# A change to a kernel

A Trainium2 kernel in raw Bass. Each change is traced through the code before it is run; then its result is given, and at the end why.

## The inputs

The reference program's inputs, by name, type and shape:

~~~text
L0_attn_x: float32 [16, 512, 128]
L0_attn_M_init: float32 [128, 128]
L0_attn_eta_w: float32 [128]
L0_attn_eta_b: float32 [1]
L0_attn_alpha_w: float32 [128]
L0_attn_alpha_b: float32 [1]
L0_attn_gate_w: float32 [128]
L0_attn_gate_b: float32 [1]
L0_attn_vg_w1: float32 [128, 128]
L0_attn_vg_w2: float32 [128, 128]
L0_ffn_Wq: float32 [128, 128]
L0_ffn_bq: float32 [128]
L0_ffn_Wk: float32 [128, 128]
L0_ffn_bk: float32 [128]
L0_ffn_Wv: float32 [128, 128]
L0_ffn_bv: float32 [128]
L0_ffn_Wo: float32 [128, 128]
L0_ffn_bo: float32 [128]
L0_ffn_router_w: float32 [128, 1]
L0_ffn_router_b: float32 [1]
L0_ffn_W1: float32 [4, 128, 512]
L0_ffn_b1: float32 [4, 512]
L0_ffn_W2: float32 [4, 512, 128]
L0_ffn_b2: float32 [4, 128]
L0_ffn_ln1_g: float32 [128]
L0_ffn_ln1_b: float32 [128]
L0_ffn_ln2_g: float32 [128]
L0_ffn_ln2_b: float32 [128]
~~~

## The kernel

This version passes the check below. Parts that the changes do not touch are left out, as marked.

~~~python
from collections import namedtuple
from contextlib import ExitStack
import concourse.bass as bass
from concourse import mybir
F32 = mybir.dt.float32
BF16 = mybir.dt.bfloat16
I32 = mybir.dt.int32
ACT = mybir.ActivationFunctionType
ALU = mybir.AluOpType
AX = mybir.AxisListType
P = 128
EPS = 1e-5
# ... lines 13 to 20 left out
def memory_program(nc, io, x_tok, vg_t, ident, ones, later_loads):
    B, S, D = io.x.shape
# ... lines 23 to 28 left out
    G = 2
    GB = B // G
# ... lines 31 to 34 left out
    with ExitStack() as ctx:
        def sb(name, shape, dt=F32):
            return ctx.enter_context(nc.sbuf_tensor(name, shape, dt))
        def sem(name):
            return ctx.enter_context(nc.semaphore(name))
# ... lines 40 to 47 left out
        with ExitStack() as c2:
            def sb2(name, shape, dt=F32):
                return c2.enter_context(nc.sbuf_tensor(name, shape, dt))
            def sem2(name):
                return c2.enter_context(nc.semaphore(name))
# ... lines 53 to 86 left out
            rstd_done = sem2("rstd_done")
# ... lines 88 to 106 left out
            block = c2.enter_context(nc.Block())
# ... lines 108 to 111 left out
            @block.sync
# ... lines 113 to 116 left out
            @block.scalar
            def _(act):
# ... lines 119 to 127 left out
                def spread(b, r):
                    act.wait_ge(t_done, b + 1)
                    at = slice(b, b + 1) if b.__class__ is int else bass.ds(b, 1)
                    act.activation(xhat[:, at, :, 0:CH], ps_t[:, r, :].rearrange("p (a c t) -> p a c t", a=1, t=CH),
# ... lines 132 to 150 left out
            @block.gpsimd
            def _(pool):
# ... lines 153 to 169 left out
                for q in range(QUARTERS):
                    at = quarter(q)
                    pool.wait_ge(vareps_done, q + 1)
                    pool.tensor_tensor(rstd[:, at], vareps[:, at], neghalf[:, at], ALU.pow).then_inc(rstd_done, 1)
                    pool.wait_ge(rstd_done, q + 1)
                    pool.tensor_tensor(sumsq[:, 0, at], meanvar[:, at, 1], rstd[:, at], ALU.mult).then_inc(sumsq_step, 1)
                    pool.wait_ge(sumsq_step, 3 * q + 1)
                    pool.tensor_tensor(sumsq[:, 1, at], sumsq[:, 0, at], rstd[:, at], ALU.mult).then_inc(sumsq_step, 1)
                    pool.wait_ge(sumsq_step, 3 * q + 2)
                    pool.tensor_scalar(sumsq[:, 2, at], sumsq[:, 1, at], float(D), 1e-10, ALU.mult, ALU.max)\
                        .then_inc(sumsq_step, 1)
                    pool.wait_ge(sumsq_step, 3 * q + 3)
                    pool.tensor_tensor(kinv[:, at], sumsq[:, 2, at], neghalf[:, at], ALU.pow).then_inc(kinv_done, 1)
                    halves = halfmask[:].rearrange("p (a h) -> p a h", a=1).broadcast_to([P, TQ, HALVES])
                    pool.wait_ge(kinv_done, q + 1)
                    pool.tensor_tensor(key_w[:, at, 0, :], kinv[:, at].rearrange("p (i a) -> p i a", a=1)
                                       .broadcast_to([P, TQ, HALVES]), halves, ALU.mult).then_inc(key_w_done, 1)
                    pool.wait_ge(key_w_done, 2 * q + 1)
                    pool.tensor_tensor(key_w[:, at, 1, :], halves, key_w[:, at, 0, :], ALU.subtract).then_inc(key_w_done, 1)
            @block.tensor
# ... lines 190 to 234 left out
            @block.vector
            def _(dve):
# ... lines 237 to 246 left out
                def normalise(q):
                    dve.wait_ge(rstd_done, q + 1)
# ... lines 249 to 269 left out
                for part in range(2):
                    at = slice(part * B // 4, (part + 1) * B // 4)
                    dve.wait_ge(sig_done, (part + 1) * B // 4)
                    dve.tensor_reduce(sig_sum[:, at], sig[:, at].rearrange("p m (c t) -> p m c t", t=CH), AX.X, ALU.add)\
# ... lines 274 to 293 left out
        with ExitStack() as c3:
            def sb3(name, shape, dt=F32):
                return c3.enter_context(nc.sbuf_tensor(name, shape, dt))
            def sems(name):
                return [c3.enter_context(nc.semaphore(f"{name}{g}")) for g in range(G)]
# ... lines 299 to 311 left out
            scale = sb3("scale", [P, G, GB])
# ... lines 313 to 325 left out
            block = c3.enter_context(nc.Block())
# ... lines 327 to 334 left out
            def at(c):
                return slice(c, c + 1) if c.__class__ is int else bass.ds(c, 1)
            @block.tensor
            def _(pe):
                pe.wait_ge(start_done, 2)
                def body(c, first, last):
                    for g in range(G):
                        if not first:
                            pe.wait_ge(mt_done[g], c * GB)
                        for b in range(GB):
                            mm = pe.matmul(ps_y[g][:, b // HB, (b % HB) * CW:(b % HB + 1) * CW], mt[:, g * GB + b, :],
                                           xhat[:, g * GB + b, at(c), :], start=True, stop=True)
# ... lines 347 to 376 left out
            @block.scalar
# ... lines 378 to 393 left out
            @block.gpsimd
            def _(pool):
                pool.memset(half[:], 0.5).then_inc(start_done, 1)
                def body(c, first, last):
# ... lines 398 to 401 left out
                    for g in range(G):
                        if last:
                            continue
                        if not first:
                            pool.wait_ge(scale_done[g], c)
                            pool.tensor_tensor(keep[:, g:g + 1], coef_keep[:, at(c), g * GB:(g + 1) * GB], scale[:, g:g + 1],
# ... lines 408 to 418 left out
            @block.vector
            def _(dve):
# ... lines 421 to 423 left out
                def body(c, first, last):
# ... lines 425 to 428 left out
                    for g in range(G):
                        if not first:
# ... lines 431 to 435 left out
                            dve.tensor_scalar(scale[:, g], norm_inv[:, g], 30.0, 1.0, ALU.mult, ALU.min)\
# ... lines 437 to 443 left out
                        else:
                            dve.wait_ge(scale_done[g], c)
                            s = scale[:, g].rearrange("p (k b a) -> p k b a", k=2, a=1)
# ... lines 447 to 449 left out
                    def error(g):
# ... lines 451 to 454 left out
                        dve.wait_ge(err_done[g], c + 1)
                        dve.tensor_tensor(err_s[:, g:g + 1], err[:, g:g + 1], coef_err[:, at(c), g * GB:(g + 1) * GB],
                                          ALU.mult).then_inc(errs_done[g], 1)
                        dve.wait_ge(errs_done[g], c + 1)
                        dve.tensor_tensor(diag[:, g], ident[:].rearrange("p (a d) -> p a d", a=1).broadcast_to([P, GB, D]),
                                          err_s[:, g].rearrange("p (b a) -> p b a", a=1).broadcast_to([P, GB, D]),
                                          ALU.mult).then_inc(diag_done[g], 1)
                    def outputs(g):
                        dve.wait_ge(v_mm[g], c + 1)
                        dve.wait_ge(y_done[g], c + 1)
                        dve.tensor_tensor(vg_t[:, g * GB:(g + 1) * GB, bass.ds(c * CH, CH)],
                                          ps_v[g][:].rearrange("p (b t) -> p b t", t=CH), y[:, g], ALU.add)\
                           .then_inc(v_done[g], 1)
                    def update(g):
                        dve.wait_ge(mta_done[g], c + 1)
                        if not first:
                            dve.wait_ge(ssq_done[g], c * GB)
                        for b in range(GB):
                            if b % HB == 0:
                                dve.wait_ge(spread_mm[g], c * 2 + (b // HB + 1))
                            dve.scalar_tensor_tensor(
                                out=mt[:, g * GB + b, :], in0=ps_y[g][:, b // HB, (b % HB) * D:(b % HB + 1) * D],
                                scalar=key[:, g * GB + b, at(c)], in1=mta[:, g * GB + b, :],
                                op0=ALU.mult, op1=ALU.add).then_inc(mt_done[g], 1)
                    if not last:
                        for g in range(G):
                            dve.wait_ge(h_done[g], c + 1)
                            dve.tensor_reduce(hsum[:, g], hid[:, g].rearrange("p (b t) -> p b t", t=CH), AX.X, ALU.add)\
                               .then_inc(hsum_done[g], 1)
                        error(0)
                        error(1)
                    outputs(0)
                    if not last:
                        update(0)
                        update(1)
                    outputs(1)
                steps(nc.vector, body)
def attention_program(nc, io, x_tok, vg_t, ident, ones, rows_dram, SEG, row_w, count, passed_by, loaded):
    B, S, D = io.x.shape
    H = 16
    HD = D // H
    SCALE = HD ** -0.5
    T = S // P
    PAIRS = H // 2
    LOADS = 12
    QUADS = H // 4
    TERMS = 6
    HROWS = TERMS * HD
    PROWS = 2 * HROWS
    SHIFTS = 3
    KROWS = PROWS + 2 * SHIFTS
    Q_PARTS = (0, 0, 1, 0, 1, 2)
    K_PARTS = (1, 0, 0, 2, 1, 0)
    SLOTS = 32
    UNITS = 64
# ... lines 510 to 518 stand in the diff
        return 0 <= i + d < B
    def uses_before(i, name):
        order = [n for n, _, _ in MISC]
        if i.__class__ is int:
            n = sum(valid(k, d) for k in range(FIRST, i) for _, _, d in MISC)
            return n + sum(valid(i, d) for _, _, d in MISC[:order.index(name)])
        return i * len(MISC) + (uses_before(LOOP_FROM, MISC[0][0]) + order.index(name) - LOOP_FROM * len(MISC))
    def used(i, name):
        if i.__class__ is int and not valid(i, [d for n, _, d in MISC if n == name][0]):
            return 0
        return uses_before(i, name) + 1
    def slot_of(name):
        return [s for n, s, _ in MISC if n == name][0]
    def wait(engine, semaphore, value):
        if value.__class__ is not int or value > 0:
            engine.wait_ge(semaphore, value)
            if engine.engine == mybir.EngineType.SP:
                engine.sem_inc(sp_passed, 1)
    def steps(engine, body):
        for i in range(FIRST, LOOP_FROM):
            body(i, i % 2)
        with engine.Fori(0, (LOOP_TO - LOOP_FROM) // 2) as n:
            for r in range(2):
                body(n * 2 + (LOOP_FROM + r), r)
        for i in range(LOOP_TO, LAST + 1):
            body(i, i % 2)
    def on(i, d):
        return i.__class__ is not int or valid(i, d)
    sp_passed, pool_passed, _ = passed_by
    with ExitStack() as ctx:
        def sb(name, shape, dt=F32):
            return ctx.enter_context(nc.sbuf_tensor("a_" + name, shape, dt))
        def sem(name):
            return ctx.enter_context(nc.semaphore("a_" + name))
        wq, wk, wv, wo, bqk, rows_b, router_b, w_in = loaded
        vg_now = sb("vg_seq", [P, S])
        stats = sb("stats", [P, T, 6])
        mv = sb("mv", [P, T, 2])
        vareps = sb("vareps", [P, T])
        rstd = sb("rstd", [P, T])
        neghalf = sb("neghalf", [P, T])
        z = sb("z", [P, T, D])
        z_t = sb("z_t", [P, S])
        qk = sb("qk", [P, 2, S])
        parts = sb("parts", [P, 3, 2, S], BF16)
        qs = [sb(f"qs{r}", [P, PAIRS, S], BF16) for r in range(2)]
        ks = [sb(f"ks{r}", [P, H, S], BF16) for r in range(2)]
        v_c = [sb(f"v_c{r}", [P, T, D]) for r in range(2)]
        vaug = [sb(f"vaug{r}", [P, T, H, VW]) for r in range(2)]
        mx = sb("mx", [P, 2, H // 2 * T])
        mparts = sb("mparts", [H // 2 * T, 2, SHIFTS, P], BF16)
        mrest = sb("mrest", [H // 2 * T, P])
        minus = sb("minus", [SHIFTS, S], BF16)
        prob = sb("prob", [P, RING, 4, S])
        o_t = sb("o_t", [P, 2, S])
        rden = sb("rden", [P, T, 4])
# ... lines 575 to 593 left out
        ps_s = ctx.enter_context(nc.psum_tensor("ps_s", [P, 2, 2, S], F32))
# ... lines 595 to 599 left out
        misc_full = sem("misc_full")
# ... lines 601 to 605 left out
        rstd_done = sem("rstd_done")
        z_done = sem("z_done")
        zb_done = sem("zb_done")
# ... lines 609 to 621 left out
        qk_mm = sem("qk_mm")
        exp_done = sem("exp_done")
        pv_mm = sem("pv_mm")
# ... lines 625 to 629 left out
        rstd2_done = sem("rstd2_done")
# ... lines 631 to 635 left out
        keys_done = sem("keys_done")
# ... lines 637 to 641 left out
        block = ctx.enter_context(nc.Block())
# ... lines 643 to 657 left out
        @block.sync
        def _(sp):
# ... lines 660 to 687 left out
            def body(i, r):
# ... lines 689 to 691 left out
                if on(i, 1):
                    wait(sp, spilled, SPILLS * (i + 2))
                    wait(sp, qk_mm, i * SLOTS)
# ... lines 695 to 704 left out
                if on(i, 2):
                    wait(sp, qk_mm, i * SLOTS + SLOTS // 2)
# ... lines 707 to 711 left out
        @block.tensor
        def _(pe):
            pe.wait_ge(w_in, 16 * LOADS)
            pe.wait_ge(consts, CONSTS)
            pe.wait_ge(kconst, 64)
            def misc(i, r, name):
                wait(pe, misc_free, uses_before(i, name))
                tiles = [slice(t * P, (t + 1) * P) for t in range(T)]
                if name == "vg":
                    wait(pe, vg_copied, i + 3)
                    for t in tiles:
                        mm = pe.transpose(ps_m[:, t], vg_now[:, t], ident[:])
                elif name == "z":
                    wait(pe, z_done, T * (i + 3))
                    for n, t in enumerate(tiles):
                        mm = pe.transpose(ps_m[:, t], z[:, n, :], ident[:])
                elif name in "qkv":
                    if name == "v":
                        for t in tiles:
                            mm = pe.matmul(ps_m[:, t], z_t[:, t], wv[:], start=True, stop=True)
                    else:
                        mm = pe.matmul(ps_m[:], (wq if name == "q" else wk)[:], z_t[:], start=True, stop=True)
                elif name[:2] == "mx":
                    half = int(name[2])
                    wait(pe, max_done, UNITS * (i + 1) if half else UNITS * (i + 1) + UNITS // 2)
                    mm = pe.transpose(ps_m[0:H // 2 * T, 0:P], mx[:, half, :], ident[:])
                elif name[0] == "o":
                    g = int(name[1])
                    wait(pe, o_done, QUADS * (i - 1) + g + 1 if g == 3 else QUADS * i + g + 1)
                    for t in tiles:
                        mm = pe.transpose(ps_m[:, t], o_t[:, g % 2, t], ident[:])
                elif name == "at":
                    for n, t in enumerate(tiles):
                        mm = pe.transpose(ps_m[:, t], attn[:, n].rearrange("p h d -> p (h d)"), ident[:])
                elif name == "wo":
                    for t in tiles:
                        mm = pe.matmul(ps_m[:, t], a_t[:, t], wo[:], start=True, stop=True)
                elif name == "rk":
                    wait(pe, hot_done, i)
                    ahead = hot[:].rearrange("p t e -> p (t e)")
                    for k in range(T + 1):
                        mm = pe.matmul(ps_m[:, 0:(T + 1) * E], (ones if k else lower)[:],
                                       ahead[:, (T - k) * E:(2 * T + 1 - k) * E], start=(k == 0), stop=(k == T))
                mm.then_inc(misc_full, 1)
            def maxima_of(i, r, n):
                h, qt = n // T, n % T
                wait(pe, max_done, UNITS * (i + 1) + n - 1)
                pe.matmul(ps_x[:, n % 2, :], qs[1 - r][0:PROWS, h // 2, qt * P:(qt + 1) * P],
                          ks[1 - r][0:PROWS, h, :], start=True, stop=True).then_inc(mx_mm, 1)
            def values(b, r, v):
                g, kt = v // T, v % T
                wait(pe, exp_done, b * SLOTS + 2 * v + 2)
                if kt == 0:
                    wait(pe, o_done, QUADS * b + g)
                if v == 0:
                    wait(pe, vaug_done, b + 1)
                for j in range(4):
                    mm = pe.matmul(ps_o[32 * j:32 * j + VW, :], vaug[r][:, kt, 4 * g + j, :], prob[:, v % RING, j, :],
                                   start=(kt == 0), stop=(kt == T - 1))
# ... lines 771 to 779 stand in the diff
                        if s == SLOTS // 2:
                            wait(pe, st1_in, STACKS * (i + 2))
                        maxima_of(i, r, 2 * s)
                    if on(i, 0):
                        pair, kt = 2 * (s // 8) + s % 2, (s // 2) % T
                        if s == 0:
                            wait(pe, sh0_in, SHIFTED * (i + 1))
                        if s == SLOTS // 2:
                            wait(pe, sh1_in, SHIFTED * (i + 1))
                        wait(pe, exp_done, i * SLOTS + s - 1)
                        for hh in range(2):
                            mm = pe.matmul(ps_s[:, s % 2, hh, :], ks[r][0:KROWS, 2 * pair + hh, kt * P:(kt + 1) * P],
                                           qs[r][0:KROWS, pair, :], start=True, stop=True)
                        mm.then_inc(qk_mm, 1)
                    if on(i, 1):
                        maxima_of(i, r, 2 * s + 1)
                    if s % 2 == 0:
                        if s < 4 and on(i, -1):
# ... lines 798 to 809 stand in the diff
                    if s == slot_of("at") and on(i, -1):
                        act.wait_ge(misc_full, used(i, "at"))
                        act.activation(a_t[:], ps_m[:], ACT.Copy).then_inc(misc_free, 1)
                    for n, name in enumerate("qk"):
                        if s == slot_of(name) and on(i, 2):
                            act.wait_ge(misc_full, used(i, name))
                            if n == 0:
                                wait(act, split_step, 2 * (i + 2))
                            act.activation(qk[:, n, :], ps_m[:], ACT.Identity, bias=bqk[:, n:n + 1]).then_inc(qk_done, 1)
                            if n == 0:
                                wait(act, spilled, SPILLS * (i + 2))
                            act.activation(parts[:, 0, n, :], ps_m[:], ACT.Identity, bias=bqk[:, n:n + 1])\
                               .then_inc(misc_free, 1)
# ... lines 823 to 834 stand in the diff
                            act.wait_ge(pv_mm, b * (SLOTS // 2) + 4 * g + 4)
                            wait(act, misc_full, (used(i - 1, "o2"), used(i, "o3"), used(i, "o0"), used(i - 1, "o1"))[g])
                            act.activation(o_t[:, g % 2, :], ps_o[:], ACT.Copy).then_inc(o_done, 1)
            steps(nc.scalar, body)
        @block.gpsimd
        def _(pool):
            pool.memset(neghalf[:], -0.5).then_inc(consts, 1)
            pool.memset(minus[:], -1.0).then_inc(consts, 1)
            pool.memset(hot[:], 0.0).then_inc(consts, 1)
            pool.memset(vaug[0][:], 0.0).then_inc(consts, 1)
            pool.memset(vaug[1][:], 0.0).then_inc(consts, 1)
            pool.memset(lower[:], 1.0).then_inc(consts, 1)
            pool.memset(row[:], 0.0).then_inc(consts, 1)
            pool.iota(e_iota[:], [[0, T], [1, E]], base=0, channel_multiplier=0, allow_small_or_imprecise_dtypes=True)\
                .then_inc(consts, 1)
            pool.iota(count[:], [[SEG, E]], base=0, channel_multiplier=0, allow_small_or_imprecise_dtypes=True)\
                .then_inc(consts, 1)
            pool.iota(number[:], [[P, T]], base=0, channel_multiplier=1, allow_small_or_imprecise_dtypes=True)\
                .then_inc(consts, 1)
            pool.wait_ge(consts, 12)
            pool.affine_select(out=lower[:], in_=lower[:], compare_op=ALU.is_gt, fill=0.0, base=0,
                               pattern=[[1, P]], channel_multiplier=-1).then_inc(consts, 1)
            for r in range(2):
                last = pool.memset(vaug[r][:, :, :, HD:HD + 1], 1.0)
            last.then_inc(consts, 1)
            pool.wait_ge(w_in, 16 * LOADS)
            def passed():
                pool.sem_inc(pool_passed, 1)
            def body(i, r):
                if on(i, 2):
                    wait(pool, misc_full, used(i - 1, "vg"))
                    passed()
                    pool.tensor_copy(vg_now[:].rearrange("p (a s) -> p a s", a=1), vg_t[:, seq(i + 2), :]).then_inc(vg_copied, 1)
                if on(i, 1):
                    wait(pool, misc_free, used(i - 1, "v"))
                    wait(pool, pv_mm, i * (SLOTS // 2))
                    passed()
                    pool.tensor_copy(vaug[1 - r][:, :, :, 0:HD],
                                     v_c[1 - r][:].rearrange("p t (h d) -> p t h d", d=HD)).then_inc(vaug_done, 1)
                if on(i, 2):
                    wait(pool, vareps_done, i + 3)
                    passed()
                    pool.tensor_tensor(rstd[:], vareps[:], neghalf[:], ALU.pow).then_inc(rstd_done, 1)
                    wait(pool, z_done, T * (i + 3))
                    wait(pool, vg_copied, i + 3)
                    passed()
                    pool.tensor_tensor(vg_t[:, seq(i + 2), :].rearrange("p a (t d) -> p (a t) d", d=D), z[:],
                                       bcast_rows(bo), ALU.add).then_inc(zb_done, 1)
                if on(i, -1):
                    wait(pool, vareps2_done, i)
                    passed()
                    pool.tensor_tensor(rstd2[:], vareps2[:], neghalf[:], ALU.pow).then_inc(rstd2_done, 1)
                if on(i, 2):
                    b = i + 2
                    flat = [parts[:, n].rearrange("p s t -> p (s t)") for n in range(3)]
                    left = qk[:].rearrange("p s t -> p (s t)")
                    pool.wait_ge(qk_done, 2 * b + 2)
                    passed()
                    pool.wait_ge(misc_free, used(i, "k"))
                    passed()
                    pool.tensor_tensor(left, left, flat[0], ALU.subtract).then_inc(split_step, 1)
                    pool.wait_ge(middle_done, b + 1)
                    passed()
                    pool.tensor_tensor(flat[2], left, flat[1], ALU.subtract).then_inc(split_step, 1)
                if on(i, -1):
                    wait(pool, tnorm_done, T * i)
                    passed()
                    pool.tensor_tensor(tnorm[:], tnorm[:], bcast_rows(ln_g), ALU.mult).then_inc(x2_step, 1)
                    wait(pool, scattered, 16 * T * (i - 1))
                    pool.wait_ge(x2_step, 2 * i - 1)
                    passed()
                    pool.tensor_tensor(row[:, :, 0:D], tnorm[:], bcast_rows(ln_b), ALU.add).then_inc(x2_step, 1)
                    pool.tensor_copy(row[:, :, D:2 * D], x_tok[:, tokens(i - 1), :]).then_inc(res_done, 1)
                    pool.tensor_copy(row[:, :, 2 * D], number[:]).then_inc(res_done, 1)
                    pool.wait_ge(res_done, 2 * i)
                    passed()
                    pool.tensor_scalar(number[:], number[:], float(S), 0.0, ALU.add, ALU.add).then_inc(x2_done, 1)
                    pool.wait_ge(x2_step, 2 * i)
                    passed()
                    pool.tensor_tensor(tnorm[:], row[:, :, 0:D], bcast_rows(rw), ALU.mult).then_inc(kprod_done, 1)
                if on(i, -1):
                    pool.wait_ge(pos_done, i)
                    pool.wait_ge(x2_done, i)
                    passed()
                    for t in range(T):
                        pool.indirect_dma_start(rows_dram, bass.IndirectOffsetOnAxis(ap=pos_i[:, t:t + 1], axis=0),
# ... lines 921 to 927 stand in the diff
            dve.wait_ge(w_in, 16 * LOADS)
            dve.wait_ge(consts, CONSTS)
            def split_maxima(b, half, r, use):
                n = 2 * b + half
                rows = slice(0, H // 2 * T)
                dve.wait_ge(misc_full, use)
                wait(dve, (sh0_in, sh1_in)[half], SHIFTED * b)
                dve.tensor_copy(mparts[:, half, 0, :], ps_m[rows, 0:P]).then_inc(msplit_step, 1)
                dve.wait_ge(msplit_step, 3 * n + 1)
                dve.tensor_tensor(mrest[:], ps_m[rows, 0:P], mparts[:, half, 0, :], ALU.subtract).then_inc(misc_free, 1)
                dve.wait_ge(misc_free, use)
                dve.tensor_copy(mparts[:, half, 1, :], mrest[:]).then_inc(msplit_step, 1)
                dve.wait_ge(msplit_step, 3 * n + 2)
                dve.tensor_tensor(mparts[:, half, 2, :], mrest[:], mparts[:, half, 1, :], ALU.subtract)\
                   .then_inc(msplit_step, 1)
            def normalise_quad(b, g, use):
                dve.wait_ge(misc_full, use)
                sums = ps_m[:].rearrange("p (t j c) -> p t j c", t=T, c=VW)
                dve.reciprocal(rden[:].rearrange("p t (j a) -> p t j a", a=1), sums[:, :, :, HD:HD + 1]).then_inc(rden_done, 1)
                dve.wait_ge(rden_done, QUADS * b + g + 1)
                dve.tensor_tensor(attn[:, :, 4 * g:4 * g + 4, :], sums[:, :, :, 0:HD],
                                  rden[:].rearrange("p t (j a) -> p t j a", a=1).broadcast_to([P, T, 4, HD]),
# ... lines 950 to 1010 stand in the diff
                        dve.wait_ge(route_step, n + 1)
                        dve.tensor_scalar(route[:, 1, :], route[:, 0, :], router_b[:, 0:1], None, ALU.add)\
                           .then_inc(route_step, 1)
                        dve.wait_ge(route_step, n + 2)
                        dve.tensor_copy(route_i[:, 0, :], route[:, 1, :]).then_inc(route_step, 1)
                        dve.wait_ge(route_step, n + 3)
                        dve.tensor_tensor(route[:, 2, :], route_i[:, 0, :], route[:, 1, :], ALU.is_gt).then_inc(route_step, 1)
# ... lines 1018 to 1031 stand in the diff
                        dve.tensor_tensor(place[:], ranks[:, 0:T, :], count[:].rearrange("p (a e) -> p a e", a=1)
                                          .broadcast_to([P, T, E]), ALU.add).then_inc(place_step, 1)
                        dve.wait_ge(place_step, 3 * i - 2)
                        dve.tensor_tensor(count[:], count[:], ranks[:, T, :], ALU.add).then_inc(misc_free, 1)
                        dve.wait_ge(misc_free, used(i, "rk"))
                        dve.tensor_tensor(place[:], place[:], hot[:, T:2 * T, :], ALU.mult).then_inc(place_step, 1)
                        dve.wait_ge(place_step, 3 * i - 1)
# ... lines 1039 to 1053 stand in the diff
                        for n in (2 * s, 2 * s + 1):
                            h, qt = n // T, n % T
                            half = h // (H // 2)
                            col = (h % 2 * (PAIRS // 2) + h // 2 % (PAIRS // 2)) * T + qt
                            if n == 0:
                                wait(dve, misc_full, used(i - 1, "mx0"))
                            if n == UNITS // 2:
                                wait(dve, misc_full, used(i, "mx1"))
                            dve.wait_ge(mx_mm, UNITS * (i + 1) + n + 1)
                            dve.tensor_reduce(mx[:, half, col:col + 1], ps_x[:, n % 2, :], AX.X, ALU.max)\
                               .then_inc(max_done, 1)
            steps(nc.vector, body)
def experts_program(nc, io, ident, rows_dram, seg, row_w, block_w, count, passed_by, out):
    B, S, D = io.x.shape
    E, _, F = io.W1.shape
    N = B * S
    NB = N // block_w + E - 1
    T = block_w // P
    FT = F // P
    RING = 3
    LOOPS = (NB - RING - 1) // RING
    assert NB == RING * (LOOPS + 1) + 1
    sp_passed, pool_passed, dve_passed = passed_by
    with ExitStack() as ctx:
        def sb(name, shape, dt=F32):
            return ctx.enter_context(nc.sbuf_tensor("e_" + name, shape, dt))
        def sem(name):
            return ctx.enter_context(nc.semaphore("e_" + name))
        padding = sb("padding", [P, T, row_w])
        numbers = sb("numbers", [P, T])
        seg_start = sb("seg_start", [P, E])
        block_no = sb("block_no", [P, NB])
        filled = sb("filled", [P, E])
        blocks_i = sb("blocks_i", [P, 3, E], I32)
        count_i = sb("count_i", [P, E], I32)
        n_blocks = sb("n_blocks", [P, E])
        ends = sb("ends", [P, E])
        passed_e = sb("passed_e", [P, NB, E])
        expert = sb("expert", [P, NB])
        first = sb("first", [P, NB])
        table = sb("table", [P, 2, NB], I32)
        work = sb("work", [P, 3, NB])
        neghalf = sb("neghalf", [P, T])
        ln_gb = sb("ln_gb", [P, 2, D])
        rows = [sb(f"rows{r}", [P, T, row_w]) for r in range(RING)]
        w1 = [sb(f"w1{r}", [P, F]) for r in range(RING)]
        w2 = [sb(f"w2{r}", [P, FT, D]) for r in range(RING)]
        biases_all = sb("biases_all", [P, E, FT + 1])
        biases = [sb(f"biases{r}", [P, 1, FT + 1]) for r in range(RING)]
        x_t = [sb(f"x_t{r}", [P, block_w]) for r in range(RING)]
        hid = [sb(f"hid{r}", [P, FT, block_w]) for r in range(RING)]
        y_t = [sb(f"y_t{r}", [P, block_w]) for r in range(RING)]
        r_in = sb("r_in", [P, T, D])
        stats = sb("stats", [P, T, 6])
        mv = sb("mv", [P, T, 2])
# ... lines 1109 to 1111 left out
        ids = [sb(f"ids{r}", [P, T], I32) for r in range(RING)]
        result = [sb(f"result{r}", [P, T, D]) for r in range(RING)]
# ... lines 1114 to 1122 left out
        rows_in = [sem(f"rows_in{r}") for r in range(RING)]
        weights_in = [sem(f"weights_in{r}") for r in range(RING)]
# ... lines 1125 to 1135 left out
        rstd_done = sem("rstd_done")
# ... lines 1137 to 1140 left out
        sent = [sem(f"sent{r}") for r in range(RING)]
        block = ctx.enter_context(nc.Block())
        def wait(engine, semaphore, value):
            if value.__class__ is not int or value > 0:
                engine.wait_ge(semaphore, value)
        def blocks(engine, body):
            for j in range(RING):
                body(j, j, 0)
            with engine.Fori(0, LOOPS) as n:
                for r in range(RING):
                    body(n * RING + (RING + r), r, n + 1)
# ... lines 1152 to 1154 left out
        @block.gpsimd
        def _(pool):
# ... lines 1157 to 1165 left out
            def body(j, r, before):
                pool.wait_ge(vareps_done, j + 1)
                pool.tensor_tensor(rstd[:], vareps[:], neghalf[:], ALU.pow).then_inc(rstd_done, 1)
# ... lines 1169 to 1176 left out
            for r in range(RING):
                pool.wait_ge(sent[r], 16 * T * ((NB - 1 - r) // RING + 1))
        @block.sync
        def _(sp):
# ... lines 1181 to 1197 left out
            def body(j, r, before):
                at = slice(j, j + 1) if j.__class__ is int else bass.ds(j, 1)
                wait(sp, result_done, j + (1 - RING))
                sp.sem_inc(sp_passed, 1)
                wait(sp, y_done, j + (1 - RING))
                sp.sem_inc(sp_passed, 1)
                start = sp.value_load(table[0:1, 1, at], min_val=0, max_val=E * seg + (E - 2) * block_w)
                sp.dma_start(rows[r][:], rows_dram[bass.ds(start, block_w), :].rearrange("(t p) w -> p t w", p=P))\
                  .then_inc(rows_in[r], 16)
                e = sp.value_load(table[0:1, 0, at], min_val=0, max_val=E - 1)
# ... lines 1208 to 1212 left out
        @block.tensor
        def _(pe):
# ... lines 1215 to 1226 left out
            def layer2(j, r, before):
                wait(pe, y_done, j)
                for f in range(FT):
                    if f == FT // 2 and (j.__class__ is not int or j < NB - 1):
                        turn(j + 1, (r + 1) % RING, before + 1 + (r == RING - 1))
# ... lines 1232 to 1240 left out
            def body(j, r, before):
                layer1(j, r, before + 1)
                if j.__class__ is not int or j > 0:
                    back(j - 1, (r - 1) % RING)
# ... lines 1245 to 1248 left out
        @block.scalar
        def _(act):
# ... lines 1251 to 1264 left out
            def body(j, r, before):
                act.wait_ge(weights_in[r], 48 * (before + 1))
                middle(j, r)
                if j.__class__ is not int or j < NB - 1:
                    inputs(j + 1, (r + 1) % RING)
# ... lines 1270 to 1272 left out
        @block.vector
        def _(dve):
# ... lines 1275 to 1303 left out
            def body(j, r, before):
# ... lines 1305 to 1320 left out
                dve.wait_ge(rstd_done, j + 1)
# ... lines 1322 to 1332 left out
def program(nc, io, out):
    B, S, D = io.x.shape
# ... lines 1335 to 1339 left out
    with ExitStack() as ctx:
# ... lines 1341 to 1345 left out
        with ExitStack() as tokens:
            x_tok = tokens.enter_context(nc.sbuf_tensor("x_tok", [P, TILES, D], F32))
            vg_t = tokens.enter_context(nc.sbuf_tensor("vg_t", [P, B, S], F32))
            wq, wk, wv, wo = (tokens.enter_context(nc.sbuf_tensor(n, [P, D], F32)) for n in ("wq", "wk", "wv", "wo"))
            bqk, rows_b, router_b = (tokens.enter_context(nc.sbuf_tensor(n, shape, F32))
                                     for n, shape in (("bqk", [P, 2]), ("rows_b", [P, 5, D]), ("router_b", [P, 1])))
            params_in = tokens.enter_context(nc.semaphore("params_in"))
            def later_loads(sp):
                for n, w in enumerate((io.Wq, io.Wk, io.Wv, io.Wo)):
                    sp.dma_start((wq, wk, wv, wo)[n][:], w).then_inc(params_in, 16)
# ... lines 1356 to 1362 left out
            attention_program(nc, io, x_tok, vg_t, ident, ones, rows_dram, SEG, ROW_W, count, passed_by,
                              (wq, wk, wv, wo, bqk, rows_b, router_b, params_in))
# ... lines 1365 to 1378 left out
~~~

## The check

Each version is built for the chip and then run in the instruction-level simulator with its race detector on. The run must end, and the outputs must be finite and agree with the reference within bounds. A version can fail by a data race, a semaphore race, a deadlock, NaN or inf, wrong values, a read of memory that it has not written, or a refusal by the build. The simulator fills memory that was never written with NaN and refuses most reads of bytes that still belong to an earlier tile. The race detector takes semaphore waits and drains, with what follows from them, as order. Queue order serves between TensorE's matmuls and transposes, except in the row-tile case below; on another engine it does not order a compute instruction's write after an earlier compute instruction's read, whatever the distance. It also counts as data races, when nothing orders them, two engines on one PSUM bank and 32-partition quadrant, reads included; two matmuls from different row tiles of one tiling mode into one bank and quadrant; and two Pool instructions in which different Q7 cores both read or both write the same 16 partitions, the cores being counted from each operand's start partition. A wait on an engine's compute instruction covers its earlier compute instructions. Most reads of SBUF or PSUM bytes last written under another tensor's name are refused, padding included.

## Change 1, to the kernel above

~~~diff
--- before.py
+++ after.py
@@ -510,9 +510,9 @@
     VW = 32
     RING = 4
     E = io.W1.shape[0]
-    MISC = (("mx1", 1, 0), ("vg", 3, 2), ("o3", 5, -1), ("at", 7, -1), ("z", 9, 2), ("wo", 10, -1), ("q", 12, 2),
-            ("k", 13, 2), ("o0", 14, 0), ("v", 16, 2), ("mx0", 18, 1), ("o1", 21, 0), ("rk", 26, -1), ("o2", 29, 0))
-    MIDDLE = 16
+    MISC = (("mx1", 1, 0), ("vg", 3, 2), ("o3", 5, -1), ("at", 7, -1), ("z", 9, 2), ("wo", 11, -1), ("q", 13, 2),
+            ("k", 15, 2), ("v", 17, 2), ("mx0", 19, 1), ("o0", 21, 0), ("o1", 23, 0), ("rk", 27, -1), ("o2", 29, 0))
+    MIDDLE = 18
     LOOP_FROM, LOOP_TO = 2, 14
     FIRST, LAST = -2, B
     def valid(i, d):
@@ -771,9 +771,6 @@
                 mm.then_inc(pv_mm, 1)
             def body(i, r):
                 for s in range(SLOTS):
-                    for name, at, d in MISC:
-                        if at == s and on(i, d):
-                            misc(i, r, name)
                     if on(i, 1):
                         if s == 0:
                             wait(pe, st0_in, STACKS * (i + 2))
@@ -798,12 +795,21 @@
                             values(i - 1, 1 - r, 14 + s // 2)
                         if s >= 4 and on(i, 0):
                             values(i, r, s // 2 - 2)
+                    for name, at, d in MISC:
+                        if at == s and on(i, d):
+                            misc(i, r, name)
             steps(nc.tensor, body)
         @block.scalar
         def _(act):
             act.wait_ge(w_in, 16 * LOADS)
             def body(i, r):
                 for s in range(SLOTS):
+                    if on(i, 0):
+                        act.wait_ge(qk_mm, i * SLOTS + s + 1)
+                        if s % 2 == 0:
+                            wait(act, pv_mm, i * (SLOTS // 2) + s // 2 + 1 - RING)
+                        act.activation(prob[:, (s // 2) % RING, 2 * (s % 2):2 * (s % 2) + 2, :], ps_s[:, s % 2],
+                                       ACT.Exp, scale=SCALE).then_inc(exp_done, 1)
                     if s == slot_of("z") and on(i, 2):
                         act.wait_ge(misc_full, used(i, "z"))
                         act.activation(z_t[:], ps_m[:], ACT.Copy).then_inc(misc_free, 1)
@@ -823,12 +829,6 @@
                     if s == MIDDLE and on(i, 2):
                         act.wait_ge(split_step, 2 * (i + 2) + 1)
                         act.activation(parts[:, 1], qk[:], ACT.Identity).then_inc(middle_done, 1)
-                    if on(i, 0):
-                        act.wait_ge(qk_mm, i * SLOTS + s + 1)
-                        if s % 2 == 0:
-                            wait(act, pv_mm, i * (SLOTS // 2) + s // 2 + 1 - RING)
-                        act.activation(prob[:, (s // 2) % RING, 2 * (s % 2):2 * (s % 2) + 2, :], ps_s[:, s % 2],
-                                       ACT.Exp, scale=SCALE).then_inc(exp_done, 1)
                     for g, at, d in ((3, 3, -1), (0, 11, 0), (1, 19, 0), (2, 27, 0)):
                         if s == at and on(i, d):
                             b = i + d
@@ -921,7 +921,7 @@
                                                 row[:, t, :], None).then_inc(scattered, 16)
             steps(nc.gpsimd, body)
             pool.wait_ge(scattered, 16 * T * B)
-        @block.vector
+        block.vector
         def _(dve):
             for r in range(2):
                 dve.memset(ks[r][:].rearrange("p h t -> p (h t)").bitcast(F32), 0.0).then_inc(consts, 1)
@@ -950,61 +950,63 @@
                                   ALU.mult).then_inc(misc_free, 1)
             def body(i, r):
                 for s in range(SLOTS):
-                    if s == 1 and on(i, 0):
+                    if s == 2 and on(i, 0):
                         split_maxima(i, 1, r, used(i, "mx1"))
-                    if s == 3 and on(i, 2):
+                    if s == 4 and on(i, 2):
                         dve.wait_ge(misc_full, used(i, "vg"))
                         dve.tensor_tensor(x_tok[:, tokens(i + 2), :], x_tok[:, tokens(i + 2), :], by_tile(ps_m[:]), ALU.add)\
                            .then_inc(misc_free, 1)
-                    if s == 4 and on(i, 2):
+                    if s == 5 and on(i, 2):
                         for t in range(T):
                             dve.bn_stats(stats[:, t, :], x_tok[:, tile_of(i + 2, t), :]).then_inc(stat_done, 1)
-                    if s == 5 and on(i, 2):
+                    if s == 6 and on(i, 2):
                         for t in range(T):
                             dve.bn_aggr(mv[:, t, :], stats[:, t, :]).then_inc(mean_done, 1)
                         dve.wait_ge(mean_done, T * (i + 3))
                         dve.tensor_scalar(vareps[:], mv[:, :, 1], EPS, None, ALU.add).then_inc(vareps_done, 1)
-                    if s == 5 and on(i, -1):
+                    if s == 6 and on(i, -1):
                         normalise_quad(i - 1, 3, used(i, "o3"))
-                    if s == 7 and on(i, 2):
-                        dve.wait_ge(rstd_done, i + 3)
-                        wait(dve, misc_full, used(i - 1, "z"))
-                        wait(dve, zb_done, i + 2)
-                        for t in range(T):
+                    if s in (8, 9) and on(i, 2):
+                        if s == 8:
+                            dve.wait_ge(rstd_done, i + 3)
+                            wait(dve, misc_full, used(i - 1, "z"))
+                            wait(dve, zb_done, i + 2)
+                        for t in range((s - 8) * T // 2, (s - 7) * T // 2):
                             dve.tensor_scalar(z[:, t:t + 1, :], x_tok[:, tile_of(i + 2, t), :], mv[:, t, 0:1], rstd[:, t:t + 1],
                                               ALU.subtract, ALU.mult).then_inc(z_done, 1)
-                    if s == 10 and on(i, -1):
+                    if s == 12 and on(i, -1):
                         dve.wait_ge(misc_full, used(i, "wo"))
                         wait(dve, tnorm_done, T * (i - 1))
                         dve.tensor_tensor(r_in[:], vg_t[:, seq(i - 1), :].rearrange("p a (t d) -> p (a t) d", d=D),
                                           by_tile(ps_m[:]), ALU.add).then_inc(misc_free, 1)
-                    if s == 11 and on(i, -1):
+                    if s == 13 and on(i, -1):
                         dve.wait_ge(misc_free, used(i, "wo"))
                         wait(dve, mean2_done, T * (i - 1))
                         for t in range(T):
                             dve.bn_stats(stats2[:, t, :], r_in[:, t, :]).then_inc(stat2_done, 1)
-                    if s == 12 and on(i, -1):
+                    if s == 14 and on(i, -1):
                         for t in range(T):
                             dve.bn_aggr(mv2[:, t, :], stats2[:, t, :]).then_inc(mean2_done, 1)
                         dve.wait_ge(mean2_done, T * i)
                         dve.tensor_scalar(vareps2[:], mv2[:, :, 1], EPS, None, ALU.add).then_inc(vareps2_done, 1)
-                    if s == 14 and on(i, 0):
+                    if s == 22 and on(i, 0):
                         normalise_quad(i, 0, used(i, "o0"))
-                    if s == 16 and on(i, 2):
+                    if s == 18 and on(i, 2):
                         dve.wait_ge(misc_full, used(i, "v"))
                         wait(dve, vaug_done, i + 1)
                         dve.tensor_tensor(v_c[r][:], by_tile(ps_m[:]), bcast_rows(bv), ALU.add).then_inc(misc_free, 1)
-                    if s == 14 and on(i, -1):
-                        dve.wait_ge(rstd2_done, i)
-                        wait(dve, keys_done, i - 1)
-                        for t in range(T):
+                    if s in (16, 17) and on(i, -1):
+                        if s == 16:
+                            dve.wait_ge(rstd2_done, i)
+                            wait(dve, keys_done, i - 1)
+                        for t in range((s - 16) * T // 2, (s - 15) * T // 2):
                             dve.tensor_scalar(tnorm[:, t, :], r_in[:, t, :], mv2[:, t, 0:1], rstd2[:, t:t + 1],
                                               ALU.subtract, ALU.mult).then_inc(tnorm_done, 1)
-                    if s == 18 and on(i, 1):
+                    if s == 20 and on(i, 1):
                         split_maxima(i + 1, 0, 1 - r, used(i, "mx0"))
-                    if s == 21 and on(i, 0):
+                    if s == 24 and on(i, 0):
                         normalise_quad(i, 1, used(i, "o1"))
-                    if s == 22 and on(i, -1):
+                    if s == 25 and on(i, -1):
                         n = 5 * (i - 1)
                         dve.wait_ge(kprod_done, i)
                         dve.tensor_reduce(route[:, 0, :], tnorm[:], AX.X, ALU.add).then_inc(route_step, 1)
@@ -1018,14 +1020,14 @@
                         dve.wait_ge(route_step, n + 4)
                         dve.tensor_tensor(route_i[:, 1, :], route_i[:, 0, :], route[:, 2, :], ALU.subtract)\
                            .then_inc(route_step, 1)
-                    if s == 23 and on(i, -1):
+                    if s == 26 and on(i, -1):
                         dve.wait_ge(route_step, 5 * i)
                         dve.tensor_scalar(route_i[:, 2, :], route_i[:, 1, :], E - 1, None, ALU.bitwise_and)\
                            .then_inc(keys_done, 1)
                         dve.wait_ge(keys_done, i)
                         dve.tensor_tensor(hot[:, T:2 * T, :], route_i[:, 2, :].rearrange("p (t a) -> p t a", a=1)
                                           .broadcast_to([P, T, E]), e_iota[:], ALU.is_equal).then_inc(hot_done, 1)
-                    if s == 26 and on(i, -1):
+                    if s == 28 and on(i, -1):
                         ranks = ps_m[:, 0:(T + 1) * E].rearrange("p (t e) -> p t e", e=E)
                         dve.wait_ge(misc_full, used(i, "rk"))
                         wait(dve, scattered, 16 * T * (i - 1))
@@ -1039,15 +1041,15 @@
                         dve.tensor_reduce(route[:, 0, :], place[:], AX.X, ALU.add).then_inc(place_step, 1)
                         dve.wait_ge(place_step, 3 * i)
                         dve.tensor_copy(pos_i[:], route[:, 0, :]).then_inc(pos_done, 1)
-                    if s == 29 and on(i, 0):
+                    if s == 30 and on(i, 0):
                         normalise_quad(i, 2, used(i, "o2"))
-                    if s == 3 and on(i, 2):
+                    if s == 4 and on(i, 2):
                         dve.wait_ge(misc_free, used(i, "vg"))
                         wait(dve, mean_done, T * (i + 2))
-                    if s == 4 and on(i, 2):
+                    if s == 5 and on(i, 2):
                         dve.wait_ge(stat_done, T * (i + 3))
                         wait(dve, z_done, T * (i + 2))
-                    if s == 11 and on(i, -1):
+                    if s == 13 and on(i, -1):
                         dve.wait_ge(stat2_done, T * i)
                         wait(dve, tnorm_done, T * (i - 1))
                     if on(i, 1):
~~~

### Trace

1. The diff in order.
 - MISC and MIDDLE: new slots for "wo" 11, "q" 13, "k" 15, "v" 17, "mx0" 19, "o0" 21, "o1" 23, "rk" 27. "o0" moves behind "mx0". MIDDLE goes from 16 to 18. This touches the single buffer `ps_m` and the counts of `misc_full` and `misc_free`.
 - TensorE body: `misc(i, r, name)` moves from the head of a slot to its end.
 - ScalarE body: the Exp from `ps_s` to `prob` moves from after the MIDDLE copy to the slot's head. It touches `qk_mm`, `pv_mm`, `exp_done`.
 - Vector block of attention: `@block.vector` becomes `block.vector` before `def _(dve):`.
 - Vector body: slots shift by one to eight, and the `z` and `tnorm` loops are split over two slots each (8 and 9, 16 and 17).

2. MISC counting. `uses_before` takes positions from the tuple's order, and `len(MISC)` is still 14. The new order is mx1 1, vg 3, o3 5, at 7, z 9, wo 11, q 13, k 15, v 17, mx0 19, o0 21, o1 23, rk 27, o2 29. Slots rise along the tuple, so the TensorE issue order equals the counting order. For i = 5, in the dynamic loop, `uses_before(i, "o0")` is 10 above the base of the trip, and ten entries precede it. The numbers agree.

3. Does a consumer now wait in a slot that comes before something TensorE needs? For "v", `misc` runs at the end of slot 17 and VectorE's `if s == 18` frees it. VectorE reaches slot 18 after the maxima of slot 17, whose matmuls TensorE issues in slot 17 before `misc`. "mx0" at 19 waits for that release. This cycle does not form.

4. "o0" at slot 21 waits `o_done >= QUADS * i + 1`. ScalarE raises it in its slot 11, after `pv_mm >= 16i + 4`, which `values(i, r, 3)` meets in TensorE slot 10. ScalarE's g = 2 copy into `o_t[:, 0]` in slot 27 waits `used(i, "o0")`, met in slot 21. Its g = 3 copy in the next trip waits `used(i - 1, "o1")`, slot 23 of the earlier trip. Both producers come earlier.

5. Exp at the head of a slot. It waits `qk_mm >= 32i + s + 1`, and TensorE issues that score matmul in slot s before its `misc` of the slot. In slot 0 of a trip, `pv_mm >= 16i + 1 - 4` needs `values` of the previous trip up to v = 12, issued in its slot 28. The wait sits before the write of `prob`, as before. TensorE's next score pair still waits `exp_done >= 32i + s - 1`, so the `ps_s` halves stay guarded.

6. MIDDLE at 18: `act.wait_ge(split_step, 2 * (i + 2) + 1)` follows ScalarE's "k" copy in slot 15. GpSimd's subtraction waits `qk_done` and `misc_free` for "k", both raised by that slot. This wait is satisfiable if GpSimd itself advances.

7. The vector split loops: for T tiles, `range((s - 8) * T // 2, (s - 7) * T // 2)` gives 0 to T/2 in slot 8 and T/2 to T in slot 9. Together these make T increments of `z_done`, and TensorE's "z" in slot 9 waits `T * (i + 3)`. TensorE issues the slot 9 maxima before that wait, so VectorE can pass slot 8's maxima and reach slot 9. The same arithmetic holds for `tnorm` with 16 and 17. No count is lost within the body.

8. Is the vector body emitted at all? In the other blocks the line `@block.sync`, `@block.tensor` and so on hands the function that follows to the block. The new line reads
 `block.vector`
 `def _(dve):`
 The first is a bare expression: it reads an attribute and discards it. The second merely binds the name `_`. Nothing calls it afterwards, and no printed line passes it to the block. `steps(nc.vector, body)` stands inside the function, so it never runs. The attention Block therefore has no VectorE instructions from this function.

9. What others wait for from it. The removed stream holds two `dve.memset(ks[r]...)` with `.then_inc(consts, 1)`, and every increment of `vareps_done`, `z_done`, `max_done`, `msplit_step`, `pos_done` and `hot_done` that is printed.

10. GpSimd's preamble run by hand: seven memsets (`neghalf`, `minus`, `hot`, `vaug[0]`, `vaug[1]`, `lower`, `row`) take `consts` to 7, and three iotas to 10. Then comes `pool.wait_ge(consts, 12)`. The two missing counts match exactly the two `ks` memsets of the vector function. With them gone the value stays at 10 and GpSimd stops there, before its `affine_select`.

11. Could a left-out line of another engine raise `consts` to 12? Lines 643 to 657 and 660 to 687 are not printed, so this one count alone should not carry the finding. Further waits settle it. In the first trip, i = -2, `on(i, 2)` holds, and GpSimd meets `wait(pool, vareps_done, i + 3)`, that is 1. The printed increment is `dve.tensor_scalar(vareps...).then_inc(vareps_done, 1)`, inside the lost function. TensorE in that trip reaches "vg" in slot 3, which has no vector need, but "z" in slot 9 waits `misc_free` for the "vg" release, which is VectorE's `x_tok` addition, and `z_done >= T`. Both come only from the lost function, so TensorE stops too.

12. ScalarE in trip -2 waits in slot 9 for `misc_full >= used(i, "z")`, which TensorE never raises. The engines all end up waiting on counts that have no remaining source.

13. Could something else fail sooner? The name `_` is legal Python, and a discarded attribute raises nothing in itself. Unused semaphore waits are ordinary instructions, so no hardware rule refuses them. Reading `ks` unwritten is not reached, because TensorE first meets `pe.wait_ge(consts, CONSTS)` and later stops at "z" in trip -2, while `maxima_of` starts only where `on(i, 1)` holds, i = -1. The memory program ahead keeps its own vector blocks and is unchanged.

14. Weighing: the schedule shift closes in every place followed. The missing `@` is certain on every schedule, and its first effect is GpSimd held at `consts` 10 of 12, with TensorE unable to pass "z". The forecast is a stop with instructions waiting for ever, in the attention block's first trip at the latest.

Verdict before the run: it deadlocks (chance of passing: 2 in 100).

### Result

The version deadlocked.

~~~text
DeadlockException: Deadlock detected!
simulate(): machine quiescent with 15 timeline(s) still parked — deadlock:
  Core 0: PL waits for an instruction of its own.
  The program has branches, so an instruction said to be still to come may never run.
  Core 0: PL is stuck at I-5521 (TensorScalarAffineSelect, kernel.py:855): a_consts (Sem
~~~

## Trying a fix

Steps 8 and 10 found this fault. The message's PL is GpSimd, I-5521 is the `affine_select` into `lower`, and `a_consts` is `consts`, which `pool.wait_ge(consts, 12)` guards; the semaphore text is cut. The repair must give the vector function back to the Block.

~~~diff
--- before.py
+++ after.py
@@ -922,5 +922,5 @@
             steps(nc.gpsimd, body)
             pool.wait_ge(scattered, 16 * T * B)
-        block.vector
+        @block.vector
         def _(dve):
             for r in range(2):
~~~

The decorator emits the VectorE stream again, so the two `ks` memsets bring `consts` from 10 to 12 and `vareps_done`, `z_done` and `max_done` have their source. The new risk is the shifted schedule, which had not run with VectorE present. Its slots rise in the order of `MISC`, and each printed release of `ps_m` precedes the next use. Left-out SyncE lines keep some doubt, but a pass is likely. Chance of passing: 90 in 100.

The patched version passed the check.

The run confirms that the restored decorator ends the deadlock and that the shifted schedule passes with VectorE present, though the patched version was not run on a chip. The patch cures the fault. It adds no wait and gives up only the dropped `@`, so all new slots, the split loops and the earlier Exp stay. The other blocks printed keep their decorators, so no second place needs mending.

## Why change 1 failed

The deciding rule comes from the code: a Block receives an engine's function through the decorator, and a `wait_ge` needs enough increments from instructions that really exist. Before the change, the function under `@block.vector` supplied the two counts of `consts` that GpSimd's own ten leave missing.

A chip would be harmed too (not run). The Trainium skill's page on debugging hangs names unsatisfiable semaphore waits as a cause of kernel hangs.

The trace in hindsight. The forecast before the run was right, and by the real cause. The deciding steps 8 and 10 hold.

Step 13 is false in "later stops at "z" in trip -2", and step 14 repeats it with "TensorE unable to pass "z"". TensorE never reaches "z": "vg" in slot 3 first needs `vg_copied` at 1, and in the printed code only GpSimd's body raises that, behind the stuck wait. `pe.wait_ge(consts, CONSTS)` may stop TensorE earlier still, but the value of `CONSTS` is left out. Step 11's path to "z" holds only on its own supposition that `consts` reaches 12.

Step 11's doubt about left-out lines that might raise `consts` is settled by the message. The patched version keeps the new schedule and passes, which supports steps 2 to 7.

To carry over. When a change touches the line that registers an engine's function with its block, check that the decorator is still there. If it is not, count what the other engines' first waits lose, beginning with a shared start-up semaphore.
